# A change to a kernel

A Trainium2 kernel in raw Bass. Each change is traced through the code before it is run; then its result is given, and at the end why.

## The inputs

From the reference program:

~~~python
kernel_name = 'mk_decoder_preln_d1_seqx_r4_5aa9d0'
~~~

The reference program's inputs, by name, type and shape:

~~~text
x: float32 [8, 100, 256]
ctx_1024: float32 [8, 361, 256]
L0_attn_Wq: float32 [256, 256]
L0_attn_bq: float32 [256]
L0_attn_Wk: float32 [256, 256]
L0_attn_bk: float32 [256]
L0_attn_Wv: float32 [256, 256]
L0_attn_bv: float32 [256]
L0_attn_Wo: float32 [256, 256]
L0_attn_bo: float32 [256]
L0_attn_token_positions: int32 [512]
L0_xattn_W: float32 [256, 256]
L0_xattn_b: float32 [256]
L0_ffn_Wg: float32 [256, 8]
L0_ffn_W1: float32 [8, 256, 512]
L0_ffn_W2: float32 [8, 512, 256]
~~~

## The kernel

This version passes the check below. Parts that the changes do not touch are left out, as marked.

~~~python
import concourse.bass as bass
from concourse import mybir
from concourse.alu_op_type import AluOpType as ALU
from contextlib import ExitStack
B, S, D = 8, 100, 256
H, DK = 16, 16
M = 361
E, F = 8, 512
KC = D // 128
FC = F // 128
MC = [128, 128, M - 256]
CAP = B * S // E
EPS = 1e-5
QKW = 2 * D
STACK = 64 + 3 * DK
VW = DK + 1
ROUNDS = (CAP + 7) // 8
SLOT = 128
NT = (B * S + E * (SLOT - 1)) // SLOT
NL = (B * S + SLOT - 1) // SLOT
R16 = 0
RA, RB = 64, 72
RSP = 80
RTOT, RLOW = 144, 208
RCW = 272
def decoder_layer(nc, x, ctx_t, ctx_n, wqkv_t, wo_t, biases, rope, w_x, b_x, wg, w1, w2,
                  ident, causal, router_const, tie_order, before, steps, out):
    fp32, bf16, fp16 = mybir.dt.float32, mybir.dt.bfloat16, mybir.dt.float16
    ACT = mybir.ActivationFunctionType
    AX = mybir.AxisListType
    stack = ExitStack()
    with stack:
        def sb(name, shape, dt=fp32):
            return stack.enter_context(nc.sbuf_tensor(name, shape, dt))
        def pb(name, shape):
            return stack.enter_context(nc.psum_tensor(name, shape, fp32))
        def sem(name):
            return stack.enter_context(nc.semaphore(name))
        xs = sb("xs", [S, B, D])
        wqkv = sb("wqkv", [128, KC, 3 * D])
        wo = sb("wo", [128, KC, D])
        rope_sb = sb("rope_sb", [S, 2, QKW])
        bias = sb("bias", [S, 4 * D])
# ... lines 44 to 74 left out
        zT = sb("zT", [128, KC, S])
# ... lines 76 to 78 left out
        qk = sb("qk", [S, QKW])
        st = sb("st", [S, 2, H, 4, DK], fp16)
        sTq = sb("sTq", [128, H // 2, 128], fp16)
        sTk = sb("sTk", [128, H // 2, S], fp16)
        v = sb("v", [S, D])
        vh = sb("vh", [S, H, VW], fp16)
# ... lines 85 to 87 left out
        sm = big[:, 0:H * S].rearrange("p (i h s) -> p i h s", i=4, h=4)
        pr = big[:, H * S:].rearrange("p (h s) -> p h s", h=H)
# ... lines 90 to 94 left out
        oT = sb("oT", [128, KC, S])
# ... lines 96 to 164 left out
        x_sorted = nc.dram_tensor("x_sorted", (NT * SLOT, D), fp32)[:]
        y_sorted = nc.dram_tensor("y_sorted", (NT * SLOT, D), fp32)[:]
        scores = pb("scores", [128, 4, 512])
        bank = [scores[:, i, :] for i in range(4)] + [pb(f"bank{i}", [128, 512])[:] for i in range(4, 8)]
        ld = {n: sem("ld_" + n) for n in
              ("x0", "x", "ident", "wqkv", "rope", "bias", "mask", "wo", "wx", "ctx", "rc", "w1", "w2")}
        pads_set = sem("pads_set")
# ... lines 172 to 175 left out
        z_ready, zT_made, zT_kept = sem("z_ready"), sem("zT_made"), sem("zT_kept")
        qk_made, v_made, v_kept = sem("qk_made"), sem("v_made"), sem("v_kept")
        rope_made, qk_step, qk_ready = sem("rope_made"), sem("qk_step"), sem("qk_ready")
        xb_ready = sem("xb_ready")
        hi_ready, lo_ready = sem("hi_ready"), sem("lo_ready")
        qkT_made, qkT_kept = sem("qkT_made"), sem("qkT_kept")
        v_step, v_ready = sem("v_step"), sem("v_ready")
        s_made, smax_made, sm_made, p_ready = sem("s_made"), sem("smax_made"), sem("sm_made"), sem("p_ready")
        pT_made, ph_kept, pT_kept, av_made = (sem(n) for n in ("pT_made", "ph_kept", "pT_kept", "av_made"))
        rec_made, o_ready = sem("rec_made"), sem("o_ready")
        oT_made, oT_kept = sem("oT_made"), sem("oT_kept")
        y_made, x1_ready = sem("y_made"), sem("x1_ready")
        z2_ready, z2T_made, z2T_kept = sem("z2_ready"), sem("z2T_made"), sem("z2T_kept")
        g_made, g_kept, c_kept = sem("g_made"), sem("g_kept"), sem("c_kept")
# ... lines 190 to 209 left out
        def pipeline(eng, last_lag, body):
            def at(i):
                return lambda lag: (i - lag) if 0 <= i - lag < B else None
            for i in range(last_lag + 1):
                body(at(i))
            with eng.Fori(last_lag + 1, B) as i:
                body(lambda lag: i - lag if lag else i)
            for i in range(B, B + last_lag):
                body(at(i))
        def staged(i):
            return (None if isinstance(i, int) and i >= NT else i), (None if isinstance(i, int) and i < 1 else i - 1)
        def tile_pipeline(eng, step):
            for i in range(3):
                step(i)
            with eng.Fori(3, NT - 1, 2) as i:
                step(i)
                step(i + 1)
            for i in range(NT - 1, NT + 1):
                step(i)
        def at_least(eng, s, value, most=None):
            if isinstance(value, int):
                if most is not None:
                    value = min(value, most)
                if value <= 0:
                    return
            eng.wait_ge(s, value)
        def inverse_deviation(pool, k, b, done):
            pool.wait_ge(mv_made[k], b + 1)
            nc.gpsimd.tensor_add(veps[k][:], mv[k][:, 1:2], eps[:]).then_inc(veps_made[k], 1)
            pool.wait_ge(veps_made[k], b + 1)
            at_least(pool, done, b)
            nc.gpsimd.tensor_tensor(rstd[k][:], veps[k][:], mhalf[:], ALU.pow).then_inc(rstd_made[k], 1)
        def first(b):
            return isinstance(b, int) and b == 0
        def pT_bank(g):
            return bank[5 - g % 2][0:S, 0:4 * S].rearrange("p (h s) -> p h s", h=4)
        def qkT_bank(k):
            return bank[5 - k].bitcast(fp16)[:, 0:H // 2 * S].rearrange("p (j s) -> p j s", j=H // 2)
        def head(n):
            return 2 * (n % (H // 2)) + n // (H // 2)
        block = stack.enter_context(nc.Block())
        @block.sync
        def _(sp):
            sp.dma_start(xs[:, 0, :], x[0]).then_inc(ld["x0"], 16)
            sp.dma_start(idf[:], ident).then_inc(ld["ident"], 16)
            sp.dma_start(wqkv[:], wqkv_t).then_inc(ld["wqkv"], 16)
            sp.dma_start(bias[:], biases.partition_broadcast(S)).then_inc(ld["bias"], 16)
            sp.dma_start(rope_sb[:], rope).then_inc(ld["rope"], 16)
            sp.dma_start(caus, causal).then_inc(ld["mask"], 16)
            sp.dma_start(xs[:, 1:, :], x[1:].rearrange("b s d -> s b d")).then_inc(ld["x"], 16)
            sp.dma_start(wo[:], wo_t).then_inc(ld["wo"], 16)
            sp.dma_start(wx[:], w_x).then_inc(ld["wx"], 16)
            sp.dma_start(bx[:], b_x).then_inc(ld["wx"], 16)
# ... lines 263 to 277 left out
            def load(t, k):
                at_least(sp, xT_made, t - 1)
                sp.dma_start(xg[k][:], x_sorted[bass.ds(t * SLOT, SLOT), :]).then_inc(xg_loaded[k], 16)
# ... lines 281 to 291 left out
            for b in range(B):
                sp.wait_ge(out_ready, b + 1)
                sp.dma_start(out[b], xs[:, b, :]).then_inc(out_done, 16)
            sp.wait_ge(out_done, 16 * B)
        def swapped(ap):
            return ap.rearrange("p (n j) -> p n j", j=2)
        @block.gpsimd
        def _(pool):
            nc.gpsimd.memset(eps[:], EPS).then_inc(pool_set, 1)
            nc.gpsimd.memset(mhalf[:], -0.5).then_inc(pool_set, 1)
            pool.wait_ge(pool_set, 2)
            inverse_deviation(pool, 0, 0, z_ready)
            nc.gpsimd.memset(ones[:], 1.0)
            nc.gpsimd.memset(one_row[:], 1.0).then_inc(pool_set, 1)
            nc.gpsimd.memset(zero[:], 0.0).then_inc(pool_set, 1)
            pool.wait_ge(ld["bias"], 16)
            pool.wait_ge(ld["rope"], 16)
            nc.gpsimd.tensor_mul(rb[:], bias[:, 0:QKW], rope_sb[:, 0])
            for j in range(2):
                last = nc.gpsimd.tensor_mul(swapped(rb2[:])[:, :, j], swapped(bias[:, 0:QKW])[:, :, 1 - j],
                                            swapped(rope_sb[:, 1])[:, :, j])
            last.then_inc(rb_step, 1)
            pool.wait_ge(rb_step, 1)
            nc.gpsimd.tensor_add(rb[:], rb[:], rb2[:]).then_inc(rb_step, 1)
            pool.wait_ge(rb_step, 2)
            def body(on):
                b = on(0)
                if b is not None and not first(b):
                    inverse_deviation(pool, 0, b, z_ready)
                b = on(1)
                if b is not None:
                    vv = v[:].rearrange("p (h d) -> p h d", h=H)
                    pool.wait_ge(v_step, b + 1)
                    nc.gpsimd.tensor_sub(vl[:, :, 0:DK], vv, vh[:, :, 0:DK]).then_inc(v_ready, 1)
                b = on(0)
                if b is not None:
                    pool.wait_ge(rope_made, b + 1)
                    nc.gpsimd.tensor_add(t3[:], t1[:], t2[:]).then_inc(qk_step, 1)
                    pool.wait_ge(qk_step, b + 1)
                    at_least(pool, lo_ready, 2 * b)
                    nc.gpsimd.tensor_add(qk[:], t3[:], rb[:]).then_inc(qk_ready, 1)
                    if first(b):
                        pool.wait_ge(ld["wx"], 48)
                        for c in range(KC):
                            nc.gpsimd.tensor_copy(bxw[:, c], bx[:, c:c + 1].to_broadcast([128, S])
                                                  ).then_inc(pool_set, 1)
                    pool.wait_ge(z_ready, b + 1)
                    nc.gpsimd.tensor_add(xs[:, b, :], xs[:, b, :], bias[:, 3 * D:]).then_inc(xb_ready, 1)
                    for k in range(2):
                        pool.wait_ge(hi_ready, 2 * b + k + 1)
                        nc.gpsimd.tensor_sub(st[:, k, :, 2 - k, :],
                                             qk[:, k * D:(k + 1) * D].rearrange("p (h d) -> p h d", h=H),
                                             st[:, k, :, 0, :]).then_inc(lo_ready, 1)
            pipeline(pool, 3, body)
            def body(on):
                b = on(2)
                if b is not None:
                    inverse_deviation(pool, 2, b, z3_ready)
                b = on(0)
                if b is not None:
                    inverse_deviation(pool, 1, b, z2_ready)
                b = on(2)
                if b is not None:
                    pool.wait_ge(z3_ready, b + 1)
                    nc.gpsimd.tensor_copy(z3a[:, b, :], z3[:]).then_inc(z3_stored, 1)
            pipeline(pool, 3, body)
            pool.wait_ge(z3_stored, B)
            pool.wait_ge(zeroed, 16 * NT)
            pool.wait_ge(pos_ready, 1)
            for b in range(B):
                nc.gpsimd.indirect_dma_start(x_sorted, bass.IndirectOffsetOnAxis(pos[:, b:b + 1], 0),
                                             z3a[:, b, :], None).then_inc(scattered, 16)
            pool.wait_ge(y_stored, 16 * NT)
            for b in range(B):
                nc.gpsimd.indirect_dma_start(yg[:, b, :], None, y_sorted,
                                             bass.IndirectOffsetOnAxis(pos[:, b:b + 1], 0)).then_inc(gathered[b], 16)
        @block.scalar
        def _(act):
            act.wait_ge(ld["ident"], 16)
            nc.scalar.copy(idb[:], idf[0:S, :]).then_inc(masks_cast, 1)
            nc.scalar.copy(idh[:], idf[0:S, 0:S]).then_inc(masks_cast, 1)
            act.wait_ge(ld["mask"], 16)
            nc.scalar.copy(causb[:], caus).then_inc(masks_cast, 1)
            def body(on):
                b = on(3)
                if b is not None:
                    act.wait_ge(oT_made, b + 1)
                    at_least(act, y_made, b)
                    nc.scalar.copy(oT[:].rearrange("p c s -> p (c s)"), bank[4][:, 0:KC * S]).then_inc(oT_kept, 1)
                b = on(2)
                if b is not None:
                    for g in range(4):
                        act.wait_ge(pT_made, 4 * b + g + 1)
                        at_least(act, av_made, 4 * b + g - 1)
                        nc.scalar.copy(ph[:, g % 2, :, 0:S], pT_bank(g)).then_inc(ph_kept, 1)
                b = on(1)
                if b is not None:
                    if first(b):
                        act.wait_ge(pads_set, 6)
                    act.wait_ge(v_kept, b + 1)
                    at_least(act, av_made, 4 * b)
                    nc.scalar.copy(vh[:, :, 0:DK], v[:].rearrange("p (h d) -> p h d", h=H)).then_inc(v_step, 1)
                    act.wait_ge(qkT_made, b + 1)
                    at_least(act, s_made, b)
                    for k, dst in ((0, sTq[:, :, 0:S]), (1, sTk[:])):
                        nc.scalar.copy(dst[0:STACK], qkT_bank(k)[0:STACK]).then_inc(qkT_kept, 1)
                b = on(0)
                if b is not None:
                    act.wait_ge(zT_made, b + 1)
                    at_least(act, v_made, b)
                    nc.scalar.copy(zT[:].rearrange("p c s -> p (c s)"), bank[5][:, 0:KC * S]).then_inc(zT_kept, 1)
                b = on(1)
                if b is not None:
                    act.wait_ge(sm_made, b + 1)
                    at_least(act, pT_made, 4 * b)
                    nc.scalar.activation(pr.rearrange("p h s -> p (h s)"),
                                         sm.rearrange("p i h s -> p (i h s)"), ACT.Exp).then_inc(p_ready, 1)
                b = on(0)
                if b is not None:
                    if first(b):
                        act.wait_ge(pads_set, 6)
                    act.wait_ge(qk_ready, b + 1)
                    at_least(act, qkT_made, b)
                    for k in range(2):
                        nc.scalar.copy(st[:, k, :, 0:2 + k:1 + k, :],
                                       qk[:, k * D:(k + 1) * D].rearrange("p (h o d) -> p h o d", h=H, o=1
                                                                          ).to_broadcast([S, H, 2, DK])
                                       ).then_inc(hi_ready, 1)
            pipeline(act, 3, body)
            act.wait_ge(v_made, B)
            act.wait_ge(m_kept, 1)
            def body(on):
                b = on(1)
                if b is not None:
                    act.wait_ge(z2T_made, b + 1)
                    at_least(act, g_made, b)
                    nc.scalar.copy(zT[:].rearrange("p c s -> p (c s)"), bank[0][:, 0:KC * S]).then_inc(z2T_kept, 1)
                b = on(2)
                if b is not None:
                    act.wait_ge(p2T_made, b + 1)
                    at_least(act, al_made, b)
                    nc.scalar.copy(p2T[:, 0:2].rearrange("p c s -> p (c s)"), bank[3][:, 0:2 * S]
                                   ).then_inc(p2T_kept, 1)
                    nc.scalar.copy(p2T[0:MC[2], 2], bank[3][0:MC[2], 2 * S:3 * S]).then_inc(p2T_kept, 1)
                b = on(1)
                if b is not None:
                    act.wait_ge(g_made, b + 1)
                    at_least(act, a_made, b)
                    for c in range(KC):
                        nc.scalar.activation(gT[:, c], bank[1][:, c * S:(c + 1) * S], ACT.Identity,
                                             bias=wb[:, c:c + 1]).then_inc(g_kept, 1)
                b = on(3)
                if b is not None:
                    act.wait_ge(z3T_made, b + 1)
                    at_least(act, lg_made, b)
                    nc.scalar.copy(z3c[:].rearrange("p c s -> p (c s)"), bank[5][:, 0:KC * S]).then_inc(z3T_kept, 1)
                b = on(1)
                if b is not None:
                    act.wait_ge(nb_ready, b + 1)
                    at_least(act, p2T_made, b)
                    at_least(act, r2_made, b)
                    nc.scalar.activation(p2[:], bank[2][0:S, 0:M], ACT.Exp, bias=nb[:],
                                         accum_out=l2[:]).then_inc(p2_ready, 1)
            pipeline(act, 3, body)
            act.wait_ge(route_step, 2)
            nc.scalar.activation(lge[:], lgm[:], ACT.Exp).then_inc(lge_ready, 1)
            def step(i):
                a, b = staged(i)
                if a is not None:
                    act.wait_ge(h_made, a + 1)
                    at_least(act, hT_made, a)
                    nc.scalar.activation(h, bank[1][:], ACT.Gelu).then_inc(h_kept, 1)
                if b is not None:
                    act.wait_ge(f_made, b + 1)
                    nc.scalar.copy(ya[:, b, :], bank[3][:, 0:D]).then_inc(f_kept, 1)
            tile_pipeline(act, step)
        @block.vector
        def _(dve):
            def statistics(k, b, done):
                if first(b):
                    dve.wait_ge(ld["x0"], 16)
                else:
                    dve.wait_ge(ld["x"], 16)
                dve.sem_inc(waited, 1)
                nc.vector.bn_stats(stats[k][:], xs[:, b, :]).then_inc(stats_made[k], 1)
                dve.wait_ge(stats_made[k], b + 1)
                at_least(dve, done, b)
                dve.sem_inc(waited, 1)
                nc.vector.bn_aggr(mv[k][:], stats[k][:]).then_inc(mv_made[k], 1)
            def normalised(k, b, zb, done, reader):
                dve.wait_ge(rstd_made[k], b + 1)
                at_least(dve, reader, b)
                nc.vector.tensor_scalar(zb[:], xs[:, b, :], mv[k][:, 0:1], rstd[k][:],
                                        ALU.subtract, ALU.mult).then_inc(done, 1)
            for t, value in ((st, 0.0), (sTq, 0.0), (vh, 1.0), (vl, 0.0), (ph, 0.0), (pl, 0.0)):
                nc.vector.memset(t[:], value).then_inc(pads_set, 1)
            def body(on):
                b = on(0)
                if b is not None:
                    statistics(0, b, z_ready)
                b = on(3)
                if b is not None:
                    dve.wait_ge(y_made, b + 1)
                    dve.wait_ge(xb_ready, b + 1)
                    nc.vector.tensor_tensor(xs[:, b, :], bank[7][0:S, D:2 * D], xs[:, b, :],
                                            ALU.add).then_inc(x1_ready, 1)
                b = on(0)
                if b is not None:
                    normalised(0, b, z, z_ready, zT_made)
                b = on(2)
                if b is not None:
                    for g in range(4):
                        dve.wait_ge(ph_kept, 4 * b + g + 1)
                        nc.vector.tensor_tensor(pl[:, g % 2, :, 0:S], pT_bank(g), ph[:, g % 2, :, 0:S],
                                                ALU.subtract).then_inc(pT_kept, 1)
                    dve.wait_ge(av_made, 4 * b + 4)
                    ov = bank[6][0:S, 0:H * VW].rearrange("p (h d) -> p h d", h=H)
                    nc.vector.reciprocal(rec[:], ov[:, :, DK]).then_inc(rec_made, 1)
                    dve.wait_ge(rec_made, b + 1)
                    at_least(dve, oT_made, b)
                    nc.vector.tensor_tensor(o[:].rearrange("p (h d) -> p h d", h=H), ov[:, :, 0:DK],
                                            rec[:].unsqueeze(2).to_broadcast([S, H, DK]),
                                            ALU.mult).then_inc(o_ready, 1)
                b = on(1)
                if b is not None:
                    if first(b):
                        dve.wait_ge(ld["bias"], 16)
                    dve.wait_ge(v_made, b + 1)
                    at_least(dve, v_ready, b)
                    nc.vector.tensor_tensor(v[:], bank[7][0:S, 0:D], bias[:, 2 * D:3 * D],
                                            ALU.add).then_inc(v_kept, 1)
                    dve.wait_ge(s_made, b + 1)
                    sv = scores[0:S, :, 0:4 * S].rearrange("p i (h s) -> p i h s", h=4)
                    nc.vector.tensor_reduce(smax[:], sv, AX.X, ALU.max).then_inc(smax_made, 1)
                    dve.wait_ge(smax_made, b + 1)
                    at_least(dve, p_ready, b)
                    nc.vector.tensor_tensor(sm, sv, smax[:].unsqueeze(3).to_broadcast([S, 4, 4, S]),
                                            ALU.subtract).then_inc(sm_made, 1)
                b = on(0)
                if b is not None:
                    if first(b):
                        dve.wait_ge(ld["rope"], 16)
                    dve.wait_ge(qk_made, b + 1)
                    at_least(dve, qk_step, b)
                    q = bank[6][0:S, 0:QKW]
                    nc.vector.tensor_tensor(t1[:], q, rope_sb[:, 0], ALU.mult)
                    for j in range(2):
                        last = nc.vector.tensor_tensor(swapped(t2[:])[:, :, j], swapped(q)[:, :, 1 - j],
                                                       swapped(rope_sb[:, 1])[:, :, j], ALU.mult)
                    last.then_inc(rope_made, 1)
# ... lines 542 to 547 left out
            def body(on):
                b = on(2)
                if b is not None:
                    dve.wait_ge(p2_ready, b + 1)
                    nc.vector.reciprocal(r2[:], l2[:]).then_inc(r2_made, 1)
                    dve.wait_ge(r2_made, b + 1)
                    dve.wait_ge(al_made, b + 1)
                    nc.vector.scalar_tensor_tensor(xs[:, b, :], bank[4][0:S, 0:D], r2[:], xs[:, b, :],
                                                   ALU.mult, ALU.add).then_inc(x2_ready, 1)
                    dve.wait_ge(x2_ready, b + 1)
                    statistics(2, b, z3_ready)
                b = on(0)
                if b is not None:
                    dve.wait_ge(x1_ready, b + 1)
                    statistics(1, b, z2_ready)
                b = on(2)
                if b is not None:
                    normalised(2, b, z3, z3_ready, z3T_made)
                b = on(1)
                if b is not None:
                    dve.wait_ge(g_made, b + 1)
                    dve.wait_ge(g_kept, 2 * b + 2)
                    at_least(dve, nb_ready, b)
                    nc.vector.tensor_tensor(cq[:], bank[1][0:S, 2 * S:2 * S + 1], bb[:], ALU.add).then_inc(c_kept, 1)
                    dve.wait_ge(a_made, b + 1)
                    nc.vector.tensor_reduce(mx1[:], bank[2][0:S, 0:M], AX.X, ALU.max).then_inc(mx_step, 1)
                    dve.wait_ge(c_kept, b + 1)
                    dve.wait_ge(mx_step, 2 * b + 1)
                    nc.vector.tensor_tensor(mc[:], mx1[:], cq[:], ALU.add).then_inc(mx_step, 1)
                    dve.wait_ge(mx_step, 2 * b + 2)
                    at_least(dve, p2_ready, b)
                    nc.vector.tensor_tensor(nb[:], cq[:], mc[:], ALU.subtract).then_inc(nb_ready, 1)
                b = on(0)
                if b is not None:
                    if first(b):
                        dve.wait_ge(zT_made, B)
                    normalised(1, b, z, z2_ready, z2T_made)
                b = on(3)
                if b is not None:
                    dve.wait_ge(lg_made, b + 1)
                    nc.vector.tensor_copy(lg[:, b, :], bank[6][0:S, 0:E]).then_inc(lg_kept, 1)
            pipeline(dve, 3, body)
            steps = [0]
            def link(ins):
                steps[0] += 1
                ins.then_inc(route_step, 1)
                dve.wait_ge(route_step, steps[0])
            def over_e(ap):
                return ap.unsqueeze(1).to_broadcast([S, E, B])
            by_b = lambda t: t[:].rearrange("p e b -> p b e")
            dve.wait_ge(lg_kept, B)
            link(nc.vector.tensor_reduce(lmax[:], lg[:], AX.X, ALU.max))
            link(nc.vector.tensor_tensor(lgm[:], lg[:], lmax[:].unsqueeze(2).to_broadcast([S, B, E]), ALU.subtract))
            dve.wait_ge(lge_ready, 1)
            link(nc.vector.tensor_reduce(lsum[:], lge[:], AX.X, ALU.add))
            link(nc.vector.reciprocal(lrec[:], lsum[:]))
            nc.vector.tensor_tensor(prob[:], lge[:].rearrange("p b e -> p e b"), over_e(lrec[:]),
# ... lines 605 to 620 left out
            link(nc.vector.tensor_scalar(gt[:], pTr[:], thr[:], None, ALU.is_gt))
            link(nc.vector.tensor_reduce(ngt[:], gt[:], AX.X, ALU.add))
            link(nc.vector.tensor_scalar(eq[:], pTr[:], thr[:], None, ALU.is_equal))
            nc.vector.tensor_tensor_scan(cum[:], ones[:], eq[:], 0.0, ALU.mult, ALU.add).then_inc(to_room, 1)
            dve.wait_ge(to_room, 1)
            dve.wait_ge(room_made, 1)
            link(nc.vector.tensor_scalar(room[:], bank[3][0:64, 2:3], float(CAP), None, ALU.add))
            link(nc.vector.scalar_tensor_tensor(tied[:], cum[:], room[:], eq[:], ALU.is_le, ALU.mult))
            nc.vector.tensor_tensor(sel[:], tied[:], gt[:], ALU.max).then_inc(to_sel, 1)
            dve.wait_ge(sel_made, 1)
            selv = bank[4][0:S, 0:64].rearrange("p (e b) -> p e b", e=E)
            link(nc.vector.tensor_reduce(anyone[:], selv.rearrange("p e b -> p b e"), AX.X, ALU.max))
            link(nc.vector.tensor_scalar(free[:], anyone[:], -1.0, 1.0, ALU.mult, ALU.add))
            link(nc.vector.tensor_tensor(selx[:], selv, over_e(free[:]), ALU.max))
            link(nc.vector.tensor_tensor(ps[:], selx[:], prob[:], ALU.mult))
            link(nc.vector.scalar_tensor_tensor(msk[:], selx[:], -1.0, ps[:], ALU.add, ALU.add))
            link(nc.vector.tensor_reduce(best[:], by_b(msk), AX.X, ALU.max))
            link(nc.vector.tensor_tensor(isb[:], msk[:], over_e(best[:]), ALU.is_equal))
            dve.wait_ge(ld["rc"], 64)
            link(nc.vector.tensor_tensor(wt[:], isb[:], tie[:].unsqueeze(2).to_broadcast([S, E, B]), ALU.mult))
            link(nc.vector.tensor_reduce(wmax[:], by_b(wt), AX.X, ALU.max))
            nc.vector.tensor_tensor(hot[:], wt[:], over_e(wmax[:]), ALU.is_equal).then_inc(hot_ready, 1)
            dve.wait_ge(ranks_made, 1)
            link(nc.vector.tensor_copy(count[:].rearrange("p k e b -> p (k e b)"), bank[5][0:S, 0:2 * E * B]))
            tot = count[:, 1]
            link(nc.vector.tensor_reduce(load_e[:], tot, AX.X, ALU.add))
            link(nc.vector.tensor_tensor(fills[:], load_e[:].unsqueeze(2).to_broadcast([S, E, NL]),
                                         stp[:, 0:NL].unsqueeze(1).to_broadcast([S, E, NL]), ALU.is_gt))
            link(nc.vector.tensor_reduce(tiles_e[:], fills[:], AX.X, ALU.add))
            link(nc.vector.tensor_tensor_scan(end_e[:], one_row[:, 0:E],
                                              tiles_e[:], 0.0, ALU.mult, ALU.add))
            link(nc.vector.tensor_tensor_scan(upto[:].rearrange("p e b -> p (e b)"), one_row[:],
                                              tot.rearrange("p e b -> p (e b)"), 0.0, ALU.mult, ALU.add))
            link(nc.vector.tensor_tensor(past[:], end_e[0:1, :].unsqueeze(1).to_broadcast([1, NT, E]),
                                         stp[0:1, NL:NL + NT].unsqueeze(2).to_broadcast([1, NT, E]), ALU.is_le))
            link(nc.vector.tensor_reduce(eidf[:], past[:], AX.X, ALU.add))
            nc.vector.tensor_scalar(eid[:], eidf[:], float(E - 1), None, ALU.min).then_inc(eid_ready, 1)
            link(nc.vector.tensor_tensor(upto[:], upto[:], tot, ALU.subtract))
            link(nc.vector.tensor_tensor(shift[:], end_e[:], tiles_e[:], ALU.subtract))
            link(nc.vector.scalar_tensor_tensor(shift[:], shift[:], float(SLOT), upto[:, :, 0], ALU.mult, ALU.subtract))
            link(nc.vector.tensor_tensor(place[:], upto[:], count[:, 0], ALU.add))
            link(nc.vector.tensor_tensor(place[:], place[:], shift[:].unsqueeze(2).to_broadcast([S, E, B]), ALU.add))
            link(nc.vector.tensor_tensor(mine[:], place[:], hot[:], ALU.mult))
            link(nc.vector.tensor_reduce(posf[:], by_b(mine), AX.X, ALU.add))
            nc.vector.tensor_copy(pos[:], posf[:]).then_inc(pos_ready, 1)
            def step(i):
                a, b = staged(i)
                if a is not None:
                    dve.wait_ge(xT_made, a + 1)
                    at_least(dve, h_made, a)
                    nc.vector.tensor_copy(xT.rearrange("p c s -> p (c s)"), bank[0][:, 0:KC * SLOT]
                                          ).then_inc(xT_kept, 1)
                if b is not None:
                    dve.wait_ge(hT_made, b + 1)
                    at_least(dve, f_made, b)
                    nc.vector.tensor_copy(hT.rearrange("p c s -> p (c s)"), bank[2][:]).then_inc(hT_kept, 1)
            tile_pipeline(dve, step)
            for b in range(B):
                dve.wait_ge(gathered[b], 16)
                nc.vector.scalar_tensor_tensor(xs[:, b, :], yg[:, b, :], best[:, b:b + 1], xs[:, b, :],
                                               ALU.mult, ALU.add).then_inc(out_ready, 1)
        @block.tensor
        def _(pe):
            mm = nc.tensor.matmul
            pe.wait_ge(ld["ident"], 16)
            pe.wait_ge(masks_cast, 3)
            def body(on):
                b = on(3)
                if b is not None:
                    pe.wait_ge(o_ready, b + 1)
                    for c in range(KC):
                        last = nc.tensor.transpose(bank[4][:, c * S:(c + 1) * S], o[:, c * 128:(c + 1) * 128],
                                                   idf[0:S, 0:S])
                    last.then_inc(oT_made, 1)
                    if first(b):
                        pe.wait_ge(ld["wo"], 16)
                    pe.wait_ge(oT_kept, b + 1)
                    at_least(pe, v_kept, b + 2, B)
                    for c in range(KC):
                        last = mm(bank[7][0:S, D:2 * D], oT[:, c], wo[:, c], start=(c == 0), stop=(c == KC - 1))
                    last.then_inc(y_made, 1)
                b = on(2)
                if b is not None:
                    pe.wait_ge(p_ready, b + 1)
                    def probs_transposed(g):
                        if g >= 2:
                            pe.wait_ge(pT_kept, 4 * b + g - 1)
                        for n in range(4):
                            last = nc.tensor.transpose(pT_bank(g)[:, n, :], pr[:, 4 * g + n, :], idf[0:S, 0:S])
                        last.then_inc(pT_made, 1)
                    def heads(g):
                        pe.wait_ge(pT_kept, 4 * b + g + 1)
                        if g == 0:
                            pe.wait_ge(v_ready, b + 1)
                            at_least(pe, rope_made, b + 2, B)
                        for n in range(4):
                            h = head(4 * g + n)
                            for p, w in ((ph, vh), (ph, vl), (pl, vh)):
                                last = mm(bank[6][:, h * VW:(h + 1) * VW], p[:, g % 2, n, :], w[:, h, :],
                                          start=(p is ph and w is vh), stop=(p is pl))
                        last.then_inc(av_made, 1)
                    probs_transposed(0)
                    probs_transposed(1)
                    heads(0)
                    probs_transposed(2)
                    heads(1)
                    probs_transposed(3)
                    heads(2)
                    heads(3)
                b = on(1)
                if b is not None:
                    at_least(pe, x1_ready, b - 1)
                    at_least(pe, v_kept, b)
                    for c in range(KC):
                        last = mm(bank[7][0:S, 0:D], zT[:, c], wqkv[:, c, QKW:], start=(c == 0), stop=(c == KC - 1))
                    last.then_inc(v_made, 1)
                    pe.wait_ge(lo_ready, 2 * b + 2)
                    for k in range(2):
                        for j in range(H // 2):
                            last = nc.tensor.transpose(qkT_bank(k)[0:STACK, j, :],
                                                       st[:, k, 2 * j:2 * j + 2].rearrange("p h n d -> p (h n d)")
                                                       [:, 0:STACK], idh[:])
                    last.then_inc(qkT_made, 1)
                    at_least(pe, sm_made, b)
                    for i in range(4):
                        mm(bank[i][:, 0:4 * S], idb[:], causb[:], start=True, stop=False)
                    pe.wait_ge(qkT_kept, 2 * b + 2)
                    for n in range(H):
                        r = slice(64 * (n // 8), 64 * (n // 8) + 3 * DK)
                        last = mm(bank[n // 4][:, n % 4 * S:(n % 4 + 1) * S], sTq[r, n % 8, :], sTk[r, n % 8, :],
                                  start=False, stop=(n % 4 == 3))
                    last.then_inc(s_made, 1)
                b = on(0)
                if b is not None:
# ... lines 755 to 758 left out
                    last.then_inc(zT_made, 1)
                    if first(b):
                        pe.wait_ge(ld["wqkv"], 16)
                    pe.wait_ge(zT_kept, b + 1)
                    at_least(pe, rope_made, b)
                    at_least(pe, o_ready, b - 1)
                    for c in range(KC):
                        last = mm(bank[6][0:S, 0:QKW], zT[:, c], wqkv[:, c, 0:QKW], start=(c == 0), stop=(c == KC - 1))
                    last.then_inc(qk_made, 1)
            pipeline(pe, 3, body)
# ... lines 769 to 771 left out
            for c in range(KC):
                i = slice(128 * c, 128 * c + 128)
                for k in range(KC):
                    mm(bank[c][:, 0:D], wx[:, k, i], wx[:, k, :], start=(k == 0), stop=(k == KC - 1))
                for k in range(KC):
                    mm(bank[c][:, D:D + 1], wx[:, k, i], bx[:, k:k + 1], start=(k == 0), stop=(k == KC - 1))
            for k in range(KC):
                last = mm(bank[0][0:S, D + 1:D + 2], bxw[:, k], bx[:, k:k + 1], start=(k == 0), stop=(k == KC - 1))
            last.then_inc(m_made, 1)
            pe.wait_ge(m_kept, 1)
            pe.wait_ge(ld["ctx"], 64)
            def body(on):
                b = on(1)
                if b is not None:
                    pe.wait_ge(z2_ready, b + 1)
                    at_least(pe, z2T_kept, b)
                    for c in range(KC):
                        last = nc.tensor.transpose(bank[0][:, c * S:(c + 1) * S], z[:, c * 128:(c + 1) * 128],
                                                   idf[0:S, 0:S])
                    last.then_inc(z2T_made, 1)
                b = on(2)
                if b is not None:
                    pe.wait_ge(p2_ready, b + 1)
                    at_least(pe, p2T_kept, 2 * b)
                    for c in range(3):
                        last = nc.tensor.transpose(bank[3][0:MC[c], c * S:(c + 1) * S],
                                                   p2[:, c * 128:c * 128 + MC[c]], idf[0:S, 0:S])
                    last.then_inc(p2T_made, 1)
                b = on(1)
                if b is not None:
                    pe.wait_ge(z2T_kept, b + 1)
                    at_least(pe, g_kept, 2 * b)
                    at_least(pe, c_kept, b)
                    for j in range(KC):
                        for c in range(KC):
                            mm(bank[1][:, j * S:(j + 1) * S], mx[:, c, 128 * j:128 * j + 128], zT[:, c],
                               start=(c == 0), stop=(c == KC - 1))
                    for c in range(KC):
                        last = mm(bank[1][0:S, 2 * S:2 * S + 1], zT[:, c], wb[:, c:c + 1],
                                  start=(c == 0), stop=(c == KC - 1))
                    last.then_inc(g_made, 1)
                b = on(2)
                if b is not None:
                    pe.wait_ge(p2T_kept, 2 * b + 2)
                    at_least(pe, x2_ready, b)
                    for c in range(3):
                        last = mm(bank[4][0:S, 0:D], p2T[0:MC[c], c], ctxN[0:MC[c], b, c, :],
                                  start=(c == 0), stop=(c == 2))
                    last.then_inc(al_made, 1)
                b = on(3)
                if b is not None:
                    pe.wait_ge(z3_ready, b + 1)
                    at_least(pe, z3T_kept, b)
                    for c in range(KC):
                        last = nc.tensor.transpose(bank[5][:, c * S:(c + 1) * S], z3[:, c * 128:(c + 1) * 128],
                                                   idf[0:S, 0:S])
                    last.then_inc(z3T_made, 1)
                b = on(1)
                if b is not None:
                    pe.wait_ge(g_kept, 2 * b + 2)
                    at_least(pe, p2_ready, b)
                    for c in range(KC):
                        last = mm(bank[2][0:S, 0:M], gT[:, c], ctxT[:, b, c, :], start=(c == 0), stop=(c == KC - 1))
                    last.then_inc(a_made, 1)
                b = on(3)
                if b is not None:
                    pe.wait_ge(z3T_kept, b + 1)
                    at_least(pe, lg_kept, b)
                    for c in range(KC):
                        last = mm(bank[6][0:S, 0:E], z3c[:, c], wg_sb[:, c], start=(c == 0), stop=(c == KC - 1))
                    last.then_inc(lg_made, 1)
            pipeline(pe, 3, body)
# ... lines 844 to 848 left out
            for i in range(4):
                last = mm(bank[1][0:16, i * S:(i + 1) * S], rc[:, R16 + 16 * i:R16 + 16 * i + 16], pTr[:],
                          start=True, stop=True)
            last.then_inc(half_made, 1)
            pe.wait_ge(to_top, 1)
            mm(bank[2][0:8, 0:CAP], rc[0:16, RA:RA + 8], top[:, 0:CAP], start=True, stop=True)
            mm(bank[2][0:8, CAP:2 * CAP], rc[0:16, RB:RB + 8], top[:, 0:CAP], start=True, stop=True
               ).then_inc(top_made, 1)
            pe.wait_ge(to_thr, 1)
            mm(bank[3][0:64, 0:1], rc[0:8, RSP:RSP + 64], thr8[:], start=True, stop=True).then_inc(thr_made, 1)
            pe.wait_ge(to_room, 1)
            mm(bank[3][0:64, 2:3], rc[:, RTOT:RTOT + 64], ngt[:], start=True, stop=False)
            mm(bank[3][0:64, 2:3], rc[:, RLOW:RLOW + 64], cum[:, S - 1:S], start=False, stop=True
               ).then_inc(room_made, 1)
            pe.wait_ge(to_sel, 1)
# ... lines 864 to 866 left out
            for k in range(2):
                last = mm(bank[5][0:S, k * E * B:(k + 1) * E * B], bef[:, k], hot[:].rearrange("p e b -> p (e b)"),
                          start=True, stop=True)
            last.then_inc(ranks_made, 1)
# ... lines 871 to 912 left out
def shape_constants():
# ... lines 914 to 918 left out
    sin = np.repeat(np.sin(ang), 2, axis=1) * np.tile([-1.0, 1.0], DK // 2)
# ... lines 920 to 934 left out
    return {"rope": rope.reshape(S, 2, QKW), "ident": np.eye(128, dtype=np.float32),
            "causal": np.tile(causal, (1, 4)), "router_const": rc,
# ... lines 937 to 939 left out
def kernel(**inputs):
# ... lines 941 to 944 left out
    def chunks(w):
        return w.reshape(-1, 128, w.shape[-1]).transpose(1, 0, 2)
# ... lines 947 to 966 left out
    for name, value in data.items():
        arrays[name + "_dram"] = np.ascontiguousarray(value)
        args.append(nc.dram_tensor(name + "_dram", arrays[name + "_dram"].shape, mybir.dt.float32,
                                   kind="ExternalInput").ap())
    out = nc.dram_tensor("out_dram", (B, S, D), mybir.dt.float32, kind="ExternalOutput").ap()
# ... lines 972 to 975 left out
~~~

## The check

Each version is built for the chip and then run in the instruction-level simulator with its race detector on. The run must end, and the outputs must be finite and agree with the reference within bounds. A version can fail by a data race, a semaphore race, a deadlock, NaN or inf, wrong values, a read of memory that it has not written, or a refusal by the build. The simulator fills memory that was never written with NaN and refuses most reads of bytes that still belong to an earlier tile. The race detector takes semaphore waits and drains, with what follows from them, as order. Queue order serves between TensorE's matmuls and transposes, except in the row-tile case below; on another engine it does not order a compute instruction's write after an earlier compute instruction's read, whatever the distance. It also counts as data races, when nothing orders them, two engines on one PSUM bank and 32-partition quadrant, reads included; two matmuls from different row tiles of one tiling mode into one bank and quadrant; and two Pool instructions in which different Q7 cores both read or both write the same 16 partitions, the cores being counted from each operand's start partition. A wait on an engine's compute instruction covers its earlier compute instructions. Most reads of SBUF or PSUM bytes last written under another tensor's name are refused, padding included.

## Change 1, to the kernel above

~~~diff
--- before.py
+++ after.py
@@ -320,6 +320,11 @@
                     inverse_deviation(pool, 0, b, z_ready)
                 b = on(1)
                 if b is not None:
+                    for k in range(2):
+                        pool.wait_ge(hi_ready, 2 * b + k + 1)
+                        nc.gpsimd.tensor_sub(st[:, k, :, 2 - k, :],
+                                             qk[:, k * D:(k + 1) * D].rearrange("p (h d) -> p h d", h=H),
+                                             st[:, k, :, 0, :]).then_inc(lo_ready, 1)
                     vv = v[:].rearrange("p (h d) -> p h d", h=H)
                     pool.wait_ge(v_step, b + 1)
                     nc.gpsimd.tensor_sub(vl[:, :, 0:DK], vv, vh[:, :, 0:DK]).then_inc(v_ready, 1)
@@ -337,11 +342,6 @@
                                                   ).then_inc(pool_set, 1)
                     pool.wait_ge(z_ready, b + 1)
                     nc.gpsimd.tensor_add(xs[:, b, :], xs[:, b, :], bias[:, 3 * D:]).then_inc(xb_ready, 1)
-                    for k in range(2):
-                        pool.wait_ge(hi_ready, 2 * b + k + 1)
-                        nc.gpsimd.tensor_sub(st[:, k, :, 2 - k, :],
-                                             qk[:, k * D:(k + 1) * D].rearrange("p (h d) -> p h d", h=H),
-                                             st[:, k, :, 0, :]).then_inc(lo_ready, 1)
             pipeline(pool, 3, body)
             def body(on):
                 b = on(2)
@@ -379,34 +379,14 @@
                     at_least(act, y_made, b)
                     nc.scalar.copy(oT[:].rearrange("p c s -> p (c s)"), bank[4][:, 0:KC * S]).then_inc(oT_kept, 1)
                 b = on(2)
-                if b is not None:
-                    for g in range(4):
+                def high_parts(groups):
+                    for g in groups:
                         act.wait_ge(pT_made, 4 * b + g + 1)
                         at_least(act, av_made, 4 * b + g - 1)
                         nc.scalar.copy(ph[:, g % 2, :, 0:S], pT_bank(g)).then_inc(ph_kept, 1)
-                b = on(1)
-                if b is not None:
-                    if first(b):
-                        act.wait_ge(pads_set, 6)
-                    act.wait_ge(v_kept, b + 1)
-                    at_least(act, av_made, 4 * b)
-                    nc.scalar.copy(vh[:, :, 0:DK], v[:].rearrange("p (h d) -> p h d", h=H)).then_inc(v_step, 1)
-                    act.wait_ge(qkT_made, b + 1)
-                    at_least(act, s_made, b)
-                    for k, dst in ((0, sTq[:, :, 0:S]), (1, sTk[:])):
-                        nc.scalar.copy(dst[0:STACK], qkT_bank(k)[0:STACK]).then_inc(qkT_kept, 1)
-                b = on(0)
-                if b is not None:
-                    act.wait_ge(zT_made, b + 1)
-                    at_least(act, v_made, b)
-                    nc.scalar.copy(zT[:].rearrange("p c s -> p (c s)"), bank[5][:, 0:KC * S]).then_inc(zT_kept, 1)
-                b = on(1)
-                if b is not None:
-                    act.wait_ge(sm_made, b + 1)
-                    at_least(act, pT_made, 4 * b)
-                    nc.scalar.activation(pr.rearrange("p h s -> p (h s)"),
-                                         sm.rearrange("p i h s -> p (i h s)"), ACT.Exp).then_inc(p_ready, 1)
-                b = on(0)
+                if b is not None:
+                    high_parts((0, 1))
+                b = on(1)
                 if b is not None:
                     if first(b):
                         act.wait_ge(pads_set, 6)
@@ -417,6 +397,29 @@
                                        qk[:, k * D:(k + 1) * D].rearrange("p (h o d) -> p h o d", h=H, o=1
                                                                           ).to_broadcast([S, H, 2, DK])
                                        ).then_inc(hi_ready, 1)
+                b = on(2)
+                if b is not None:
+                    high_parts((2, 3))
+                b = on(1)
+                if b is not None:
+                    act.wait_ge(v_kept, b + 1)
+                    at_least(act, av_made, 4 * b)
+                    nc.scalar.copy(vh[:, :, 0:DK], v[:].rearrange("p (h d) -> p h d", h=H)).then_inc(v_step, 1)
+                    act.wait_ge(qkT_made, b + 1)
+                    at_least(act, s_made, b)
+                    for k, dst in ((0, sTq[:, :, 0:S]), (1, sTk[:])):
+                        nc.scalar.copy(dst[0:STACK], qkT_bank(k)[0:STACK]).then_inc(qkT_kept, 1)
+                b = on(0)
+                if b is not None:
+                    act.wait_ge(zT_made, b + 1)
+                    at_least(act, v_made, b)
+                    nc.scalar.copy(zT[:].rearrange("p c s -> p (c s)"), bank[5][:, 0:KC * S]).then_inc(zT_kept, 1)
+                b = on(1)
+                if b is not None:
+                    act.wait_ge(sm_made, b + 1)
+                    at_least(act, pT_made, 4 * b)
+                    nc.scalar.activation(pr.rearrange("p h s -> p (h s)"),
+                                         sm.rearrange("p i h s -> p (i h s)"), ACT.Exp).then_inc(p_ready, 1)
             pipeline(act, 3, body)
             act.wait_ge(v_made, B)
             act.wait_ge(m_kept, 1)
@@ -489,21 +492,28 @@
                 b = on(0)
                 if b is not None:
                     statistics(0, b, z_ready)
-                b = on(3)
-                if b is not None:
-                    dve.wait_ge(y_made, b + 1)
-                    dve.wait_ge(xb_ready, b + 1)
-                    nc.vector.tensor_tensor(xs[:, b, :], bank[7][0:S, D:2 * D], xs[:, b, :],
-                                            ALU.add).then_inc(x1_ready, 1)
                 b = on(0)
                 if b is not None:
                     normalised(0, b, z, z_ready, zT_made)
                 b = on(2)
-                if b is not None:
-                    for g in range(4):
+                def low_parts(groups):
+                    for g in groups:
                         dve.wait_ge(ph_kept, 4 * b + g + 1)
                         nc.vector.tensor_tensor(pl[:, g % 2, :, 0:S], pT_bank(g), ph[:, g % 2, :, 0:S],
                                                 ALU.subtract).then_inc(pT_kept, 1)
+                if b is not None:
+                    low_parts((0, 1))
+                b = on(1)
+                if b is not None:
+                    if first(b):
+                        dve.wait_ge(ld["bias"], 16)
+                    dve.wait_ge(v_made, b + 1)
+                    at_least(dve, v_ready, b)
+                    nc.vector.tensor_tensor(v[:], bank[7][0:S, 0:D], bias[:, 2 * D:3 * D],
+                                            ALU.add).then_inc(v_kept, 1)
+                b = on(2)
+                if b is not None:
+                    low_parts((2, 3))
                     dve.wait_ge(av_made, 4 * b + 4)
                     ov = bank[6][0:S, 0:H * VW].rearrange("p (h d) -> p h d", h=H)
                     nc.vector.reciprocal(rec[:], ov[:, :, DK]).then_inc(rec_made, 1)
@@ -512,14 +522,14 @@
                     nc.vector.tensor_tensor(o[:].rearrange("p (h d) -> p h d", h=H), ov[:, :, 0:DK],
                                             rec[:].unsqueeze(2).to_broadcast([S, H, DK]),
                                             ALU.mult).then_inc(o_ready, 1)
-                b = on(1)
-                if b is not None:
-                    if first(b):
-                        dve.wait_ge(ld["bias"], 16)
-                    dve.wait_ge(v_made, b + 1)
-                    at_least(dve, v_ready, b)
-                    nc.vector.tensor_tensor(v[:], bank[7][0:S, 0:D], bias[:, 2 * D:3 * D],
-                                            ALU.add).then_inc(v_kept, 1)
+                b = on(3)
+                if b is not None:
+                    dve.wait_ge(y_made, b + 1)
+                    dve.wait_ge(xb_ready, b + 1)
+                    nc.vector.tensor_tensor(xs[:, b, :], bank[7][0:S, D:2 * D], xs[:, b, :],
+                                            ALU.add).then_inc(x1_ready, 1)
+                b = on(1)
+                if b is not None:
                     dve.wait_ge(s_made, b + 1)
                     sv = scores[0:S, :, 0:4 * S].rearrange("p i (h s) -> p i h s", h=4)
                     nc.vector.tensor_reduce(smax[:], sv, AX.X, ALU.max).then_inc(smax_made, 1)
@@ -692,13 +702,6 @@
                         last = nc.tensor.transpose(bank[4][:, c * S:(c + 1) * S], o[:, c * 128:(c + 1) * 128],
                                                    idf[0:S, 0:S])
                     last.then_inc(oT_made, 1)
-                    if first(b):
-                        pe.wait_ge(ld["wo"], 16)
-                    pe.wait_ge(oT_kept, b + 1)
-                    at_least(pe, v_kept, b + 2, B)
-                    for c in range(KC):
-                        last = mm(bank[7][0:S, D:2 * D], oT[:, c], wo[:, c], start=(c == 0), stop=(c == KC - 1))
-                    last.then_inc(y_made, 1)
                 b = on(2)
                 if b is not None:
                     pe.wait_ge(p_ready, b + 1)
@@ -720,20 +723,37 @@
                                           start=(p is ph and w is vh), stop=(p is pl))
                         last.then_inc(av_made, 1)
                     probs_transposed(0)
+                    if not first(b):
+                        pe.wait_ge(oT_kept, b)
                     probs_transposed(1)
+                b = on(1)
+                if b is not None:
+                    at_least(pe, x1_ready, b - 2)
+                    at_least(pe, v_kept, b)
+                    for c in range(KC):
+                        last = mm(bank[7][0:S, 0:D], zT[:, c], wqkv[:, c, QKW:], start=(c == 0), stop=(c == KC - 1))
+                    last.then_inc(v_made, 1)
+                b = on(2)
+                if b is not None:
                     heads(0)
                     probs_transposed(2)
                     heads(1)
                     probs_transposed(3)
                     heads(2)
+                b = on(3)
+                if b is not None:
+                    if first(b):
+                        pe.wait_ge(ld["wo"], 16)
+                    pe.wait_ge(oT_kept, b + 1)
+                    at_least(pe, v_kept, b + 2, B)
+                    for c in range(KC):
+                        last = mm(bank[7][0:S, D:2 * D], oT[:, c], wo[:, c], start=(c == 0), stop=(c == KC - 1))
+                    last.then_inc(y_made, 1)
+                b = on(2)
+                if b is not None:
                     heads(3)
                 b = on(1)
                 if b is not None:
-                    at_least(pe, x1_ready, b - 1)
-                    at_least(pe, v_kept, b)
-                    for c in range(KC):
-                        last = mm(bank[7][0:S, 0:D], zT[:, c], wqkv[:, c, QKW:], start=(c == 0), stop=(c == KC - 1))
-                    last.then_inc(v_made, 1)
                     pe.wait_ge(lo_ready, 2 * b + 2)
                     for k in range(2):
                         for j in range(H // 2):
~~~

### Trace

1. Hunks in order.
- Pool: the two `st` low-part subtractions (`hi_ready` wait, `lo_ready` increment) move from the end of lag 0 to the start of lag 1.
- ACT: `ph` copies split into groups (0,1) and (2,3); the `st` high copies move from lag 0 to lag 1, between the two halves; the `vh`, `sTq/sTk`, `zT` and Exp blocks follow.
- DVE: the `x1_ready` add (bank[7] columns D:2D) moves after `o_ready`; `pl` is split into (0,1) and (2,3); the `v` add (bank[7] columns 0:D) goes between them.
- PE: the y matmul moves between `heads(2)` and `heads(3)`; the v matmul moves after `probs_transposed(1)` with `x1_ready` at `b - 2` (was `b - 1`); a new `pe.wait_ge(oT_kept, b)` stands before `probs_transposed(1)`.

2. Orders in trip i, batch in brackets.
PE: oT(i-3); pT0(i-2), pT1; v(i-1); heads0, pT2, heads1, pT3, heads2 (i-2); y(i-3); heads3; qkT(i-1), mask, s(i-1); zT(i), qk(i).
ACT: oT(i-3); ph0, ph1; hi(i-1); ph2, ph3; vh(i-1), sT(i-1); zT(i); exp(i-1).
DVE: stats(i), norm(i); pl0, pl1; v(i-1); pl2, pl3, rec, o(i-2); x1(i-3); smax, sm(i-1); rope(i).
Pool: rstd(i); lo(i-1); vl(i-1); t3, qk(i), xb(i).

3. Does a cycle form? DVE stats(i) and norm(i) need Pool rstd(i), first in Pool's trip, and `zT_made >= i` from the earlier trip. PE oT(i-3) needs `o_ready >= i-2`, from DVE trip i-1. pT0 needs `p_ready >= i-1`, the last ACT instruction of trip i-1. pT1 with b = i-2 needs `oT_kept >= i-2`, ACT's first copy, which needs `oT_made >= i-2` (just issued) and `y_made >= i-3` (trip i-1). PE v(i-1) needs `x1_ready >= i-3`, x1(i-4) from DVE trip i-1, and `v_kept >= i-1`, also trip i-1. None of these waits look forward.

4. Middle of the trip. heads0 needs pl0, `v_ready >= i-1` (Pool vl(i-2), trip i-1) and `rope_made >= i` (rope(i-1), trip i-1). DVE v(i-1) needs `v_made >= i` and `v_ready >= i-1`. ACT hi(i-1) needs `qk_ready >= i` and `qkT_made >= i-1`, both trip i-1. ph2 needs pT2 and `av_made >= 4b+1` (heads0). y(i-3) needs `v_kept >= min(i-1, 8)`, met in trip i-1. heads3 needs pl3, after DVE v(i-1). qkT(i-1) needs `lo_ready >= 2i`; Pool lo(i-1) needs only ACT hi(i-1) and rstd(i). ACT vh(i-1) needs `av_made >= 4(i-1)`, heads3(i-2). Pool vl waits on it, then on rope(i), which needs PE qk(i), which needs ACT zT(i). No PE step before that waits on Pool past lo(i-1). Trips 8 to 10 drop the absent lags and the same waits hold. No cycle is found, and every semaphore keeps one incrementing engine with unchanged totals.

5. Bank 7, v matmul against the x1 add. Both halves, `bank[7][0:S, 0:D]` and `bank[7][0:S, D:2 * D]`, lie in one 2 KiB bank on partitions 0 to 99. PE v(i-1) waits `x1_ready >= i-3`, covering the read x1(i-4). The next read, x1(i-3), waits `y_made >= i-2`, and y(i-3) is behind v(i-1) on PE. For i = 4: v(3) waits for 1, x1(0). That closes it.

6. Bank 7, y matmul against the DVE `v` add. The line is unchanged: `at_least(pe, v_kept, b + 2, B)`. In the old order y(i-3) came at the head of the trip, and v(i-1) was made later; `v_kept >= i-1` covered the add v(i-2), the latest one. Now v(i-1) is made before y(i-3) in the same trip, and DVE reads it with `tensor_tensor(v[:], bank[7][0:S, 0:D], ...)`, raising `v_kept` to i. For i = 3: y(0) waits `v_kept >= 2`, while the add v(2) raises it to 3. Does another wait cover that add?

7. PE waits before y(i-3), with b = i-2 for the head block: heads0 `pT_kept >= 4b+1` (pl0), pT2 `4b+1` (pl0), heads1 `4b+2` (pl1), pT3 `4b+2` (pl1), heads2 `4b+3` (pl2). For i = 3, b = 1: heads2 waits `pT_kept >= 7`; counts 5, 6, 7 are pl0, pl1, pl2 of batch 1. On DVE the `v` add sits between pl1 and pl2. A wait on an engine's compute instruction covers its earlier compute instructions, so heads2's wait covers v(i-1), and y(i-3) follows heads2. In trip 9 and 10 no v add exists. The suspicion closes through `pe.wait_ge(pT_kept, 4 * b + g + 1)` at g = 2.

8. y(i-3) overwriting columns D:2D after x1(i-4) read them. For i up to 8 the v matmul's wait covers it. Trip 9: y(6) needs x1(5), DVE trip 8; pl2(7) in DVE trip 9 covers it via heads2. Trip 10: y(7) needs x1(6), DVE trip 9, now after o(7). PE in trip 10 has no lag 2 or lag 1 block. Its waits: `o_ready >= 8` (o(7)), `oT_kept >= 8`, `v_kept >= 8`. On DVE, trip 9 runs o(7) and then x1(6), so `o_ready >= 8` does not cover x1(6). ACT oT(7) waits `oT_made >= 8` and `y_made >= 7`, both from PE. `v_kept >= 8` is v(7), DVE trip 8. In the old order x1(6) stood before o(7) in trip 9, so `o_ready >= 8` covered it. Now nothing orders the read `bank[7][0:S, D:2 * D]` by x1(6) against the write by y(7): same bytes, two engines, no path. x1(6) only waits `y_made >= 7` and `xb_ready >= 7`.

9. Banks 4 and 5. `pT_bank(1)` is bank 4: pT1 waits `oT_kept >= i-2`, the ACT read of oT(i-3). PE oT(i-3) writes bank 4 after ACT read `qkT_bank(1)` in trip i-1, covered by `qkT_kept` before s; in trip 10 pl3(7) is covered by heads3. pT0 writes bank 5 after `zT_kept`. qkT follows heads3, which covers pl3 and ph3. These hold.

10. SBUF. `zT`: PE v(i-1) reads it after `zT_kept >= i`; ACT rewrites after `v_made >= i`. `qk`: Pool qk(i) waits `lo_ready >= 2i`, covering lo(i-1) and hi(i-1). `st`: hi(i-1) waits `qkT_made >= i-1`; `pads_set >= 6` stays before hi(0) and so before vh(0). `vl`: Pool waits `v_step`, which follows `av_made`. `v`: DVE waits `v_ready`. `oT`: ACT waits `y_made >= b`. Bank 6: heads0 follows rope; qk(i) waits `o_ready >= i-1`.

11. The lines of PE zT(i) and parts of the blocks between the two pipelines are left out and are not judged.

12. Steady-state trips close, the riskiest through heads2's `pT_kept` wait. The last trip does not: y(7) writes bank 7 with no order after the DVE read x1(6). The missing edge is in the semaphore graph on every schedule, and no deadlock precedes it. The run is expected to stop on a data race on bank 7 in trip 10.

Verdict before the run: it fails with a data race (chance of passing: 5 in 100).

### Result

The version failed with a data race.

~~~text
PsumBankConflict: PSUM bank conflict (core 0): PE WRITE(bank7) and the earlier DVE READ(bank7) both use PSUM bank 7, partitions 0-31, and nothing orders them: the earlier instruction is DVE instruction #133 and engine PE is only synchronized with DVE instructions through #132.
Prior Instruction I-1006 : DVE TensorTensor wait:S[xb_ready]>=7 out=[dt.float32@xs_set+1536:[[2048, 100], [1, 256]]] in=[dt.float32@bank7_set+256:[[512, 100], [1, 256]], dt.float32@xs_set+1536:[[2048, 100], [1, 256]]] op=AluOpType.add  update:S[x1_ready]++1
Current Instruction I-2146 :  PE Matmult wait:S[v_kept]>=8 out=[dt.float32@bank7_set+256:[[512, 100], [1, 256]]] in=[dt.float32@wo_set:[[512, 128], [1, 256]], dt.float32@oT_set:[[200, 128], [1, 100]]] start_tensor_calc=True stop_tensor_calc=False tile_size=(128, 128) tile_position=(0, 0) 
~~~

## Trying a fix

Step 8 found this. DVE #133, the `x1_ready` add at `xs` offset 1536, is x1(6), waiting `xb_ready` at 7; the PE write waiting `v_kept` at 8 is y(7). The repair orders each y matmul after the preceding x1 read.

~~~diff
--- before.py
+++ after.py
@@ -747,4 +747,5 @@
                     pe.wait_ge(oT_kept, b + 1)
                     at_least(pe, v_kept, b + 2, B)
+                    at_least(pe, x1_ready, b)
                     for c in range(KC):
                         last = mm(bank[7][0:S, D:2 * D], oT[:, c], wo[:, c], start=(c == 0), stop=(c == KC - 1))
~~~

For y(7) the new wait asks for seven `x1_ready` increments, so x1(6) has finished reading bank 7. No cycle arises: x1(b-1) needs y(b-1) and stands in DVE's previous trip. The next increment, x1(b), follows y(b), so the count cannot race. For batch 0 `at_least` emits nothing. The remaining risk is a later fault, hidden so far, in the second pipeline or in left-out lines that use the reordered tail. Chance of passing: 90 in 100.

The patched version passed the check.

The run confirms the added order and shows no later fault; the patched version was not run on a chip. The patch cures the fault. In trips 4 to 8 the v matmul already waits for the same `x1_ready` count, and in trip 9 the wait of `heads(2)` covers x1(5), so new order arises for y(7) alone. What is given up is the unordered overlap of y(7) with x1(6).

## Why change 1 failed

The check requires that the accesses of two engines to one PSUM bank and quadrant be ordered by semaphore waits or drains, reads included. A wait on an engine's compute instruction covers its compute instructions up to the one that it counts, and none behind it. In the passing kernel the residual add stood before the `o_ready` multiply, so the PE wait on that multiply covered the add in every trip, the drain trips included.

A chip is exposed too. The Trainium skill, "PSUM — Partial Sum Buffer", states that such an overlap raises `PSUM_COLLISION` and that colliding readers mostly get wrong data. Whether the two overlap in time, with transposes and a ScalarE copy ahead of the matmul, is not run.

The trace in hindsight. Step 8 decided it, and the run named the pair that it gives.

Step 3 is false in "DVE stats(i) and norm(i) need Pool rstd(i)": only `normalised` waits on `rstd_made` and `zT_made`. `statistics` comes first, and Pool waits for its `mv_made`. The finding of no cycle stands.

Step 7's closure through `pT_kept >= 7` recounts correctly. The patched version leaves `v_kept` at `b + 2` and passes, so no direct wait for the later `v` add was needed. Step 9's `zT_kept` order rests on the printed `pe.wait_ge(zT_kept, b + 1)` before the qk matmul and holds.

To carry over. When a PSUM read moves later in an engine's software-pipelined loop body, recheck which wait orders the next matmul into that bank after it, separately for the drain trips. There the other lags' blocks, and the waits that covered the read indirectly, are absent.
